# A change to a kernel

A Trainium2 kernel in raw Bass. Each change is traced through the code before it is run; then its result is given, and at the end why.

## The inputs

From the reference program:

~~~python
kernel_name = 'mk_adj_resnorm_d1_adj_256_bc86ed'
_drawn_inputs = setup_inputs
def setup_inputs(seed: int = 0):
    np.random.seed(seed)
    _w = jnp.asarray
    def _rec_inputs():
        import jax
        import jax.numpy as jnp
        _gk = jax.random.key(seed)
        x = -0.0005146 + 1 * jax.random.normal(jax.random.fold_in(_gk, 1), (8, 2048, 256), jnp.float32)
        _a = jax.random.bernoulli(jax.random.fold_in(_gk, 2), 0.00390625, (8, 2048, 2048))
        _a = jnp.logical_or(_a, jnp.swapaxes(_a, -1, -2))
        _a = jnp.logical_or(_a, jnp.eye(2048, dtype=bool))
        adj = _a.astype(jnp.int32)
        return x, adj
    x, adj = _rec_inputs()
    def _L0_gnn_setup():
        import jax, jax.numpy as jnp
        import numpy as np
        B, N, C, OUT, S = (4, 2048, 256, 256, 25)
        DENSITY = 0.008
        key = jax.random.key(seed)
        kA, kX, kW = jax.random.split(key, 3)
        A = jax.random.bernoulli(kA, DENSITY, (B, N, N)).astype(jnp.int32)
        X = jax.random.normal(kX, (B, N, C), dtype=jnp.float32)
        W = jax.random.normal(kW, (2 * C, OUT), dtype=jnp.float32) * np.float32(1.0 / np.sqrt(2 * C))
        b = jnp.zeros((OUT,), dtype=jnp.float32)
        return {'A': A, 'X': X, 'W': W, 'b': b}
    _L0_gnn_all = _L0_gnn_setup()
    _L0_gnn_in = {k: v for k, v in _L0_gnn_all.items() if k in ('W', 'b', )}
    del _L0_gnn_all
    return {
        "x": x,
        "adj": adj,
        "L0_gnn_W": _L0_gnn_in["W"],
        "L0_gnn_b": _L0_gnn_in["b"],
    }
def setup_inputs(seed=0):
    import zlib
    import numpy as np
    out = dict(_drawn_inputs(seed))
    spreads = {'L0_gnn_b': (0.0, 0.1)}
    factors = {}
    for name, (base, spread) in spreads.items():
        noise = np.random.default_rng([zlib.crc32(name.encode()), seed]).standard_normal(out[name].shape)
        drawn = base * np.exp(spread * noise) if base else spread * noise
        out[name] = jnp.asarray(drawn.astype(out[name].dtype))
    for name, factor in factors.items():
        out[name] = (out[name] * factor).astype(out[name].dtype)
    return out
~~~

## The kernel

This version passes the check below. Parts that the changes do not touch are left out, as marked.

~~~python
from contextlib import ExitStack
import concourse.bass as bass
from concourse import mybir
from concourse.alu_op_type import AluOpType as ALU
P = 128
S = 25
MADE = 36
TOP = 32
U = 4
PEELED = 3
L = 2
GB = 1
G = 10
RG = -(-G // 8)
EPS = 1e-5
BIG = 3.0e38
CODE = 64
ECAP = 64
ACT = mybir.ActivationFunctionType
F32 = mybir.dt.float32
BF16 = mybir.dt.bfloat16
I32 = mybir.dt.int32
AX_X = mybir.AxisListType.X
AX_XY = mybir.AxisListType.XY
def build(nc: bass.Bass, x: bass.AP, adj: bass.AP, w: bass.AP, bias: bass.AP, out: bass.AP):
    B, N, C = x.shape
    OUT = w.shape[1]
    NT = B * N // P
    KB = N // P
    KC = C // P
    NQ = KB // 4
    W8 = P // 8
    NW = KB * W8
    NCH = L * KB // GB // 4
    TURNS = KB // U
    LAST = NT + 8
# ... lines 37 to 39 left out
    with ExitStack() as ctx:
        def sb(name, shape, dt=F32):
            return ctx.enter_context(nc.sbuf_tensor(name, shape, dt))
        def pb(name, shape, dt=F32):
            return ctx.enter_context(nc.psum_tensor(name, shape, dt))
        def sem(name):
            return ctx.enter_context(nc.semaphore(name))
        def sems(name, n):
            return [sem(f"{name}{k}") for k in range(n)]
# ... lines 49 to 52 left out
        half = sb("half", [P, P], BF16)
        rank_bias = sb("rank_bias", [P, GB])
        left_band = sb("left_band", [P, KB + P], BF16)
        spread = sb("spread", [P, KB, P], BF16)
        in_all_row = sb("in_all_row", [P, 1], BF16)
        word_of = sb("word_of", [P, W8 + 1], BF16)
        key_base = sb("key_base", [P, KB, W8])
        bits = sb("bits", [P, 8], I32)
        idx_base = sb("idx_base", [P, NT])
        ones = sb("ones", [P, P])
        zeros = sb("zeros", [P, 1])
        eps_sb = sb("eps_sb", [P, 1])
        kept_edge = sb("kept_edge", [P, 1])
        ecap_sb = sb("ecap_sb", [P, 1])
        w_sb = sb("w_sb", [P, 2 * KC, OUT])
        bias_sb = sb("bias_sb", [1, OUT])
# ... lines 69 to 72 left out
        kept = sb("kept", [P, KB, P], BF16)
        rank = sb("rank", [P, KB, P], BF16)
        pick = sb("pick", [P, 2, L, KB, P], BF16)
        rest = sb("rest", [P, KB, P], BF16)
# ... lines 77 to 80 left out
        x_sb = sb("x_sb", [P, U, C])
        key = sb("key", [P, KB, W8])
        words = sb("words", [P, 8 * RG])
        words_i = sb("words_i", [P, 8 * RG], I32)
        shifted = sb("shifted", [P, 8 * RG, 8], I32)
        word_place = sb("word_place", [P, 8 * RG], I32)
        cand = sb("cand", [P, 8 * RG, 8])
        found = sb("found", [P, 8 * RG])
        missing = sb("missing", [P, 8 * RG])
        idx = sb("idx", [P, 2, 8 * RG], I32)
        rows = sb("rows", [P, 2, G + NCH, C])
        crowded = sb("crowded", [P, 4])
        above = sb("above", [P, 4])
        row_max = sb("row_max", [P, C])
        least = sb("least", [P, 1])
        doubt = sb("doubt", [P, 2, U])
        again = sb("again", [1, 2], I32)
        agg = sb("agg", [P, U, C])
# ... lines 99 to 101 left out
        filled = sb("filled", [P, TOP])
        idx_all = sb("idx_all", [P, TOP], I32)
# ... lines 104 to 111 left out
        scale = sb("scale", [P, 2, 2])
# ... lines 113 to 115 left out
        ORDER = ("mask0", "mask1", "hT", "row0", "row1", "row2", "row3", "group0", "group1", "group2", "group3", "y")
        bank = {name: ps_work[k % 3] for k, name in enumerate(ORDER)}
        ps_mask = [bank[f"mask{h}"][:].bitcast(BF16).rearrange("p (k r) -> p k r", k=8) for h in range(2)]
        ps_row = [bank[f"row{q}"][:].rearrange("p (k r) -> p k r", k=4) for q in range(NQ)]
        ps_group = [bank[f"group{q}"][:].rearrange("p (k r) -> p k r", k=4) for q in range(NQ)]
        ps_hT = bank["hT"][:].rearrange("p (k r) -> p k r", k=4)
        ps_y = bank["y"][:, 0:OUT]
        ps_misc = pb("ps_misc", [P, 512])
        n_words = KB * (W8 + 1)
        ps_words = ps_misc[:, 0:n_words].rearrange("p (k w) -> p k w", k=KB)
        ps_left = ps_misc[:, n_words:n_words + P]
        ps_count = ps_misc[:, n_words + P:n_words + P + 1]
        ps_again = ps_misc[0:1, n_words + P + 2:n_words + P + 2 + U]
        adj_in = sems("adj_in", 2)
# ... lines 130 to 146 left out
        pick_done = sem("pick_done")
        words_sum = sem("words_sum")
        words_read = sem("words_read")
        chunk_done = sems("chunk_done", NCH)
        chunk_max = sems("chunk_max", NCH)
        zeroed = sem("zeroed")
        idx_ready = sem("idx_ready")
# ... lines 154 to 175 left out
        dve_step = sem("dve_step")
        pool_step = sem("pool_step")
        block = ctx.enter_context(nc.Block())
        def steps(eng, step, last=LAST):
            for s in range(KB):
                step(s // U, s % U, None)
            with eng.Fori(1, B) as g:
                for u in range(U):
                    step(TURNS * g, u, g)
                with eng.Fori(1, TURNS) as k:
                    for u in range(U):
                        step(TURNS * g + k, u, None)
            for s in range(NT, last):
                step(s // U, s % U, None)
        def flat_steps(eng, step, last=LAST):
            for s in range(PEELED * U):
                step(s // U, s % U)
            with eng.Fori(PEELED, NT // U) as i:
                for u in range(U):
                    step(i, u)
            for s in range(NT, last):
                step(s // U, s % U)
        def lagged(i, u, lag):
            if isinstance(i, int):
                t = U * i + u - lag
                return divmod(t, U) if 0 <= t < NT else None
            return i + (u - lag) // U, (u - lag) % U
        def done(eng, sm, t, ago=0):
            if not isinstance(t, int) or t >= ago:
                eng.wait_ge(sm, t - ago + 1)
        def used(i, u):
            return U // 2 * i + u // 2
        @block.sync
        def _(sp):
            sp.dma_start(w_sb[:], w.rearrange("(k p) o -> p k o", p=P)).then_inc(w_in, 16)
            sp.dma_start(bias_sb[:], bias.rearrange("(a o) -> a o", a=1)).then_inc(w_in, 16)
            sp.dma_start(rows_all[:, 0:KB, :], x[0].rearrange("(k p) c -> p k c", p=P)).then_inc(first_in, 16)
            def load_adj(i, u):
                t, b = U * i + u, u % 2
                done(sp, sign_done, t, 2)
                sp.dma_start(adj_sb[:, b, :], adj_rows[bass.ds(t * P, P), :]).then_inc(adj_in[b], 16)
            def load_piece(i, u):
                t, b = U * i + u, u % 2
                done(sp, parts_done, t, 2)
                sp.dma_start(x_piece[:, b, :], x_rows[bass.ds((t + KB) * P, P), :]).then_inc(piece_in[b], 16)
            def load_x(i, u):
                t = U * i + u
                done(sp, residual_done, t, U)
                sp.dma_start(x_sb[:, u, :], x_rows[bass.ds(t * P, P), :]).then_inc(x_in[u], 16)
            def step(i, u, pieces=True):
                if lagged(i, u, 0):
                    load_adj(i, u)
                    if pieces:
                        load_piece(i, u)
                own = lagged(i, u, 6)
                if own:
                    load_x(*own)
            for s in range(PEELED * U):
                step(s // U, s % U)
            with sp.Fori(PEELED, NT // U - TURNS) as i:
                for u in range(U):
                    step(i, u)
            with sp.Fori(NT // U - TURNS, NT // U) as i:
                for u in range(U):
                    step(i, u, False)
            for s in range(NT, NT + 6):
                step(s // U, s % U, False)
        @block.gpsimd
        def _(pool):
            made = 0
            def then(ins):
                nonlocal made
                made += 1
                ins.then_inc(constants, 1)
                pool.wait_ge(constants, made)
            def select(ap, pattern, op, fill, base=0, cm=0):
                then(pool.affine_select(out=ap, in_=ap, pattern=pattern, compare_op=op, fill=fill, base=base,
                                        channel_multiplier=cm))
# ... lines 254 to 263 left out
            then(pool.memset(spread[:], -1.0))
            select(spread[:], [[-1, KB], [0, P]], ALU.is_equal, 0.0, cm=1)
            then(pool.memset(in_all_row[:], 1.0))
            select(in_all_row[:], [[0, 1]], ALU.is_equal, 0.0, base=-KB, cm=1)
            then(pool.memset(word_of[:, 0:W8], 0.0))
            then(pool.memset(word_of[:, W8:W8 + 1], 1.0))
            for k in range(8):
                select(word_of[:, 0:W8], [[-8, W8]], ALU.not_equal, float(2 ** k), base=-k, cm=1)
            for ap, pattern, base, cm in ((key_base[:], [[-256, NW]], 256 * NW, 0), (bits[:], [[1, 8]], 0, 0),
                                          (idx_base[:], [[N, B], [0, KB]], N, 0),
                                          (rank_bias[:], [[P, GB]], 1, 1)):
                then(pool.iota(ap, pattern=pattern, base=base, channel_multiplier=cm,
                               allow_small_or_imprecise_dtypes=True))
            for ap, value in ((ones[:], 1.0), (zeros[:], 0.0), (eps_sb[:], EPS), (ecap_sb[:], float(ECAP)),
                              (kept_edge[:], S - 4 * CODE - ECAP + 0.5)):
                then(pool.memset(ap, value))
            assert made == MADE, made
            def cut(i, u, k):
                t, b = U * i + u, u % 2
                n = 0
                def then(ins):
                    nonlocal n
                    n += 1
                    ins.then_inc(pool_step, 1)
                    pool.wait_ge(pool_step, n)
                pool.wait_ge(piece_in[b], 16 * (used(i, u) + 1))
# ... lines 290 to 309 left out
            def redo(i):
                pool.wait_ge(again_ready, i + 1)
                pool.sem_inc(redo_begun, 1)
                flag = pool.value_load(again[0:1, 0:1], min_val=0, max_val=U * P)
                with pool.If(flag > 0):
                    for u in range(U):
                        t = U * i + u
                        if u > 0:
                            pool.wait_ge(all_reduced, t)
                            pool.sem_inc(redo_begun, 1)
                        pool.iota(place, pattern=[[-1, N]], base=N, channel_multiplier=0,
                                  allow_small_or_imprecise_dtypes=True).then_inc(place_ready, 1)
                        pool.dma_start(score[:], adj_rows[bass.ds(t * P, P), :]).then_inc(all_adj_in, 16)
                        pool.wait_ge(all_idx_ready, t + 1)
                        pool.sem_inc(redo_begun, 1)
                        for k in range(S):
                            pool.indirect_dma_start(
                                out=rows_all[:, k, :], out_offset=None, in_=x_rows,
                                in_offset=bass.IndirectOffsetOnAxis(ap=idx_all[:, k:k + 1], axis=0),
                            ).then_inc(all_rows_in, 16)
                with pool.Else():
                    pool.inc_swdge_sem([all_adj_in], [16 * U])
                    pool.inc_swdge_sem([all_rows_in], [16 * S * U])
                pool.wait_ge(reviewed, i + 1)
            def step(i, u, k=None, g=0):
                if u == U - 1 and lagged(i, 0, U):
                    redo(i - 1)
                two = lagged(i, u, 2)
                if two:
                    gather(*two)
                if k is not None:
                    if u == 0:
                        pool.wait_ge(xp_ready, g + 1)
                    cut(i, u, k)
# ... lines 344 to 358 left out
        def _(dve):
            dve.wait_ge(constants, MADE)
            dve.tensor_scalar(rank_bias[:], rank_bias[:], 0.5, None, ALU.mult).then_inc(halves, 1)
            n = 0
            def then(ins):
                nonlocal n
                n += 1
                ins.then_inc(dve_step, 1)
                dve.wait_ge(dve_step, n)
            def fresh():
                nonlocal n
                dve.sem_clear(dve_step)
                n = 0
            first = rows_all[:, 0:KB, :]
# ... lines 373 to 380 left out
            def new_parts(g):
                dve.wait_ge(parts_done, KB * g)
                dve.wait_ge(chunk_done[NCH - 1], KB * g)
                then(dve.tensor_copy(xp[:], xp_next[:]))
                dve.sem_inc(xp_ready, 1)
                fresh()
            def selects(i, u):
                t, b = U * i + u, u % 2
                done(dve, rank_done[NQ - 1], t)
                for q in range(L):
                    dve.tensor_scalar(pick[:, b, q, :, :], rank[:], float(CODE + 1 + q), None,
                                      ALU.is_equal).then_inc(dve_step, 1)
                dve.tensor_scalar(rest[:], rank[:], float(CODE + 1 + L), None, ALU.is_ge).then_inc(dve_step, 1)
                nonlocal n
                n += L + 1
                dve.wait_ge(dve_step, n)
                dve.sem_inc(pick_done, 1)
                fresh()
            def extract(i, u):
                t, b = U * i + u, u % 2
                done(dve, words_sum, t)
                then(dve.scalar_tensor_tensor(out=key[:], in0=ps_words[:, :, 0:W8], scalar=0.0, in1=key_base[:],
                                              op0=ALU.is_gt, op1=ALU.mult))
                then(dve.tensor_tensor(key[:], ps_words[:, :, 0:W8], key[:], ALU.add))
                then(dve.tensor_reduce(crowded[:, u:u + 1], ps_words[:, :, W8], AX_X, ALU.add))
                then(dve.tensor_scalar(above[:, u:u + 1], ps_count, float(ECAP - S) - 0.5, None, ALU.is_lt))
                dve.sem_inc(words_read, 1)
                for r in range(RG):
                    eight = words[:, 8 * r:8 * r + 8]
                    then(dve.max(out=eight, in_=key[:]))
                    if r < RG - 1:
                        then(dve.match_replace(out=key[:], in_to_replace=eight, in_values=key[:], imm_value=0.0))
                then(dve.tensor_copy(words_i[:], words[:]))
                shape = (P, 8 * RG, 8)
                then(dve.tensor_tensor(shifted[:], words_i[:].unsqueeze(2).broadcast_to(shape),
                                       bits[:].unsqueeze(1).broadcast_to(shape), ALU.logical_shift_right))
                then(dve.tensor_scalar(shifted[:], shifted[:], 1, None, ALU.bitwise_and))
                then(dve.tensor_scalar(word_place[:], words_i[:], 8, 3, ALU.logical_shift_right,
                                       ALU.logical_shift_left))
                then(dve.tensor_tensor(cand[:], word_place[:].unsqueeze(2).broadcast_to(shape),
                                       bits[:].unsqueeze(1).broadcast_to(shape), ALU.subtract))
                then(dve.tensor_tensor(cand[:], cand[:], shifted[:], ALU.mult))
                for r in range(RG):
                    eight = found[:, 8 * r:8 * r + 8]
                    then(dve.max(out=eight, in_=cand[:]))
                    if r < RG - 1:
                        then(dve.match_replace(out=cand[:], in_to_replace=eight, in_values=cand[:], imm_value=0.0))
                then(dve.tensor_scalar(missing[:], found[:], 0.0, -1.0e6, ALU.is_equal, ALU.mult))
                then(dve.scalar_tensor_tensor(out=found[:], in0=found[:], scalar=idx_base[:, bass.ds(t, 1)],
                                              in1=missing[:], op0=ALU.subtract, op1=ALU.add))
                then(dve.tensor_scalar(idx[:, b, :], found[:], -1.0, None, ALU.mult))
                dve.sem_inc(idx_ready, 1)
                fresh()
            def chunk(i, u, c):
                t, b = U * i + u, u % 2
                done(dve, chunk_done[c], t)
                dve.tensor_reduce(rows[:, b, G + c, :], ps_pick[c % 2][:].rearrange("p o c -> p c o"), AX_X,
                                  ALU.max).then_inc(chunk_max[c], 1)
            def reduce(i, u):
                t, b = U * i + u, u % 2
                dve.wait_ge(rows_in[b], 16 * G * (used(i, u) + 1))
                done(dve, chunk_max[NCH - 1], t)
                done(dve, hT_sum, t, U)
                then(dve.tensor_reduce(row_max[:], rows[:, b, :, :].rearrange("p k c -> p c k"), AX_X, ALU.max))
                dve.sem_inc(reduced, 1)
                then(dve.tensor_scalar(agg[:, u, :], row_max[:], 0.0, None, ALU.max, ALU.min, accum_out=least[:]))
                then(dve.tensor_scalar(crowded[:, u:u + 1], crowded[:, u:u + 1], G + 0.5, None, ALU.is_gt))
                then(dve.scalar_tensor_tensor(out=least[:], in0=least[:], scalar=0.0, in1=above[:, u:u + 1],
                                              op0=ALU.is_le, op1=ALU.mult))
                then(dve.tensor_tensor(doubt[:, 0, u:u + 1], least[:], crowded[:, u:u + 1], ALU.max))
                if u == U - 1:
                    dve.sem_inc(doubt_ready, 1)
                fresh()
            def redo(i, u):
                t = U * i + u
                dve.wait_ge(all_adj_in, 16 * (t + 1))
                dve.wait_ge(place_ready, t + 1)
                then(dve.scalar_tensor_tensor(out=score_f, in0=score[:], scalar=0.0, in1=place,
                                              op0=ALU.not_equal, op1=ALU.mult))
                for r in range(TOP // 8):
                    eight = top[:, 8 * r:8 * r + 8]
                    then(dve.max(out=eight, in_=score_f))
                    if r < TOP // 8 - 1:
                        then(dve.match_replace(out=score_f, in_to_replace=eight, in_values=score_f, imm_value=0.0))
                then(dve.scalar_tensor_tensor(out=filled[:], in0=top[:], scalar=0.0,
                                              in1=top[:, 0:1].broadcast_to((P, TOP)),
                                              op0=ALU.is_equal, op1=ALU.mult))
                then(dve.tensor_tensor(filled[:], filled[:], top[:], ALU.add))
                then(dve.tensor_scalar(filled[:], filled[:], 1.0, -1.0, ALU.max, ALU.mult))
                then(dve.tensor_scalar(floor[:, 0:1], top[:, S:S + 1], 0.0, -BIG, ALU.is_gt, ALU.mult))
                then(dve.tensor_scalar(floor[:, 1:2], top[:, 0:1], 0.0, BIG, ALU.is_gt, ALU.mult))
                then(dve.tensor_scalar(idx_all[:], filled[:], idx_base[:, bass.ds(t, 1)], None, ALU.add))
                dve.sem_inc(all_idx_ready, 1)
                dve.wait_ge(all_rows_in, 16 * S * (t + 1))
                then(dve.tensor_reduce(row_max[:], rows_all[:].rearrange("p k c -> p c k"), AX_X, ALU.max))
                dve.sem_inc(all_reduced, 1)
                then(dve.tensor_scalar(agg[:, u, :], row_max[:], floor[:, 0:1], floor[:, 1:2], ALU.max, ALU.min))
                fresh()
            def review(i):
                dve.wait_ge(again_sum, i + 1)
                then(dve.tensor_reduce(again[:, 0:1], ps_again, AX_X, ALU.max))
                dve.sem_inc(again_ready, 1)
                flag = dve.value_load(again[0:1, 0:1], min_val=0, max_val=U * P)
                fresh()
                with dve.If(flag > 0):
                    for u in range(U):
                        redo(i, u)
                with dve.Else():
                    dve.sem_inc(place_ready, U)
                    dve.sem_inc(all_idx_ready, U)
                    dve.sem_inc(all_reduced, U)
                dve.sem_inc(reviewed, 1)
            def residual(i, u):
# ... lines 494 to 501 left out
                fresh()
            def scales(i, u):
                t, b = U * i + u, u % 2
                done(dve, std_done, t)
                then(dve.reciprocal(scale[:, b, 0:1], std[:, b:b + 1]))
                then(dve.scalar_tensor_tensor(out=scale[:, b, 1:2], in0=mv[:, b, 0:1], scalar=-1.0,
                                              in1=scale[:, b, 0:1], op0=ALU.mult, op1=ALU.mult))
                dve.sem_inc(scale_done, 1)
                fresh()
            def step(i, u, graph):
                one, two, three, eight = (lagged(i, u, k) for k in (1, 2, 3, 8))
                if graph is not None and u == 2:
                    new_parts(graph)
                if eight:
                    residual(*eight)
                if u == U - 1 and lagged(i, 0, U):
                    review(i - 1)
                if two:
                    extract(*two)
                    for c in range(NCH - 2):
                        chunk(*two, c)
                if one:
                    selects(*one)
                if two:
                    for c in range(NCH - 2, NCH):
                        chunk(*two, c)
                if three:
                    reduce(*three)
                if eight:
                    scales(*eight)
            steps(dve, step)
        @block.scalar
        def _(act):
            act.wait_ge(halves, 1)
            def signs(i, u):
                t, b = U * i + u, u % 2
                act.wait_ge(adj_in[b], 16 * (used(i, u) + 1))
                done(act, mask_t[1], t, 1)
                act.activation(sign_sb[:], adj_sb[:, b, :], ACT.Sign).then_inc(sign_done, 1)
            def masks(i, u):
                t = U * i + u
                if not isinstance(t, int) or t > 0:
                    act.wait_ge(rank_sum[NQ - 1], t)
                for h in range(2):
                    done(act, mask_t[h], t)
                    act.activation(mask[:, 8 * h:8 * h + 8, :], ps_mask[h], ACT.Square).then_inc(mask_done[h], 1)
            def lefts(i, u):
                t = U * i + u
                done(act, left_sum, t)
                act.activation(left[:], ps_left, ACT.Relu, scale=-1.0,
                               bias=ecap_sb[:, 0:1]).then_inc(left_done, 1)
            def keeps(i, u):
                t = U * i + u
                for q in range(NQ):
                    done(act, rank_sum[q], t)
                    if q == 0:
                        done(act, code_sum[NQ - 1], t, 1)
                    act.activation(kept[:, 4 * q:4 * q + 4, :], ps_row[q], ACT.Sign, scale=-1.0,
                                   bias=kept_edge[:, 0:1]).then_inc(kept_done[q], 1)
            def ranks(i, u):
                t = U * i + u
                for q in range(NQ):
                    done(act, code_sum[q], t)
                    if q == 0:
                        done(act, pick_done, t, 1)
                    for k in range(GB):
                        last = act.activation(rank[:, 4 * q + k:4 * q + 4:GB, :], ps_group[q][:, k::GB, :],
                                              ACT.Identity, bias=rank_bias[:, k:k + 1])
                        if k == GB - 1:
                            last.then_inc(rank_done[q], 1)
            def zero_rows(i, u):
                t, b = U * i + u, u % 2
                done(act, reduced, t, 2)
                act.activation(rows[:, b, 0:G, :].rearrange("p k c -> p (k c)"), zeros[:].broadcast_to((P, G * C)),
                               ACT.Copy).then_inc(zeroed, 1)
            def columns(i, u):
                t = U * i + u
                done(act, hT_sum, t)
                done(act, y_sum, t, 1)
                act.copy(hT[:], ps_hT).then_inc(hT_done, 1)
            def deviation(i, u):
                t, b = U * i + u, u % 2
                done(act, residual_done, t)
                act.activation(std[:, b:b + 1], mv[:, b, 1:2], ACT.Sqrt, bias=eps_sb[:, 0:1]).then_inc(std_done, 1)
            def normalise(i, u):
                t, b = U * i + u, u % 2
                done(act, scale_done, t)
                if not isinstance(i, int) or U * i + u >= 2:
                    act.wait_ge(out_done[b], 16 * used(i, u))
                act.activation(res[:, b, :], z[:, b, :], ACT.Identity, bias=scale[:, b, 1:2],
                               scale=scale[:, b, 0:1]).then_inc(res_done, 1)
                done(act, res_done, t)
                act.dma_start(out_rows[bass.ds(t * P, P), :], res[:, b, :]).then_inc(out_done[b], 16)
            def step(i, u):
                now, one, two, seven, eight, nine = (lagged(i, u, k) for k in (0, 1, 2, 7, 8, 9))
                if two:
                    zero_rows(*two)
                if one:
                    masks(*one)
                if eight:
                    deviation(*eight)
                if now:
                    signs(*now)
                if one:
                    lefts(*one)
                if seven:
                    columns(*seven)
                if one:
                    keeps(*one)
                    ranks(*one)
                if nine:
                    normalise(*nine)
            flat_steps(act, step, LAST + 1)
            for o in out_done:
                act.wait_ge(o, 16 * NT // 2)
        @block.tensor
        def _(pe):
            pe.wait_ge(constants, MADE)
            pe.wait_ge(w_in, 32)
            pe.wait_ge(xp_ready, 1)
            def flip(i, u):
                t = U * i + u
                done(pe, sign_done, t)
                for h in range(2):
                    done(pe, rank_done[2 + h], t, 1)
                    for k in range(8):
                        c = 8 * h + k
                        last = pe.transpose(ps_mask[h][:, k, :], sign_sb[:, c * P:(c + 1) * P], ident_h[:])
                    last.then_inc(mask_t[h], 1)
            def count_left(i, u):
                t = U * i + u
                done(pe, words_read, t, 1)
                for c in range(KB):
                    if c % 8 == 0:
                        done(pe, mask_done[c // 8], t)
                    last = pe.matmul(ps_left, left_band[:, KB - c:KB - c + P], mask[:, c, :], start=(c == 0), stop=(c == KB - 1))
                last.then_inc(left_sum, 1)
            def rank_in_row(i, u, q):
                t = U * i + u
                if q == 0:
                    done(pe, left_done, t)
                elif q == 2:
                    if not isinstance(t, int) or t >= 6:
                        pe.wait_ge(hT_done, t - 5)
                    else:
                        done(pe, rank_done[1], t, 1)
                elif q == 3:
                    done(pe, kept_done[0], t)
                pe.matmul(ps_row[q], rank_all[:], mask[:, 4 * q:4 * q + 4, :], start=True, stop=False)
                for k in range(4):
                    last = pe.matmul(ps_row[q][:, k, :], spread[:, 4 * q + k, :], left[:], start=False, stop=(k == 3))
                last.then_inc(rank_sum[q], 1)
            def rank_in_group(i, u, q):
                t = U * i + u
                done(pe, kept_done[q], t)
                if q < 3:
                    done(pe, kept_done[q + 1], t)
                else:
                    done(pe, rank_done[0], t)
                last = pe.matmul(ps_group[q], rank_kept[:], kept[:, 4 * q:4 * q + 4, :], start=True, stop=(GB == 1))
                for k in range(1, GB):
                    for j in range(k):
                        for m in range(0, 4, GB):
                            last = pe.matmul(ps_group[q][:, m + k, :], half[:], kept[:, 4 * q + m + j, :],
                                             start=False, stop=True)
                last.then_inc(code_sum[q], 1)
            def word_sums(i, u):
                t = U * i + u
                done(pe, pick_done, t)
                done(pe, left_done, t)
                for c in range(KB):
                    pe.matmul(ps_words[:, c, :], rest[:, c, :], word_of[:], start=True, stop=True)
                pe.matmul(ps_count, left[:], in_all_row[:], start=True, stop=True).then_inc(words_sum, 1)
            def picks(i, u, c):
                t, b = U * i + u, u % 2
                if c < 2:
                    done(pe, chunk_max[NCH - 2 + c], t, 1)
                else:
                    done(pe, chunk_max[c - 2], t)
                for o in range(4):
                    q, grp = divmod(4 * c + o, KB // GB)
                    for k in range(GB):
                        for part in range(3):
                            last = pe.matmul(ps_pick[c % 2][:, o, :], pick[:, b, q, GB * grp + k, :],
                                             xp[:, GB * grp + k, part, :], start=(k == 0 and part == 0),
                                             stop=(k == GB - 1 and part == 2))
                last.then_inc(chunk_done[c], 1)
            def doubts(i):
                pe.wait_ge(doubt_ready, i + 1)
                pe.matmul(ps_again, ones[:, 0:1], doubt[:, 0, :], start=True, stop=True).then_inc(again_sum, 1)
            def turn_h(i, u):
                t = U * i + u
                pe.wait_ge(x_in[u], 16 * (i + 1))
                if u == 0:
                    pe.wait_ge(reviewed, i + 1)
                done(pe, residual_done, t, 1)
                if isinstance(t, int) and t == 0:
                    pe.wait_ge(rank_done[1], 6)
                for c in range(KC):
                    pe.transpose(ps_hT[:, c, :], x_sb[:, u, c * P:(c + 1) * P], ident[:])
                for c in range(KC):
                    last = pe.transpose(ps_hT[:, KC + c, :], agg[:, u, c * P:(c + 1) * P], ident[:])
                last.then_inc(hT_sum, 1)
            def output(i, u):
                t = U * i + u
                done(pe, hT_done, t)
                if not isinstance(t, int) or t + 6 < NT:
                    pe.wait_ge(rank_done[1], t + 7)
                pe.matmul(ps_y, ones[0:1, :], bias_sb[:], start=True, stop=False)
                for c in range(2 * KC):
                    last = pe.matmul(ps_y, hT[:, c, :], w_sb[:, c, :], start=False, stop=(c == 2 * KC - 1))
                last.then_inc(y_sum, 1)
            def step(i, u, graph):
                one, two, seven = (lagged(i, u, k) for k in (1, 2, 7))
                if two:
                    if u == U - 1 and lagged(i, 0, U):
                        pe.wait_ge(again_ready, i)
                    word_sums(*two)
                if one:
                    flip(*one)
                if graph is not None and u == 2:
                    pe.wait_ge(xp_ready, graph + 1)
                for c in range(NCH):
                    eighth = 8 * c // NCH
                    if one and eighth == (0 if NCH < 8 else 1):
                        count_left(*one)
                    if seven and eighth == 2:
                        turn_h(*seven)
                    if one and eighth == (2 if NCH < 8 else 3):
                        rank_in_row(*one, 0)
                        rank_in_row(*one, 1)
                    if one and eighth == 4:
                        rank_in_row(*one, 2)
                        rank_in_row(*one, 3)
                        if NCH < 8:
                            rank_in_group(*one, 0)
                            rank_in_group(*one, 1)
                    if one and eighth == 5:
                        rank_in_group(*one, 0)
                        rank_in_group(*one, 1)
                    if one and eighth == 6:
                        rank_in_group(*one, 2)
                        rank_in_group(*one, 3)
                    if two:
                        picks(*two, c)
                if seven:
                    output(*seven)
                if u == 2 and lagged(i, 0, U):
                    doubts(i - 1)
            steps(pe, step)
_INS = ["x", "adj", "L0_gnn_W", "L0_gnn_b"]
def kernel(**inputs):
# ... lines 754 to 759 left out
    for name in _INS:
        a = _np.ascontiguousarray(inputs[name])
        arrays[f"in_{name}_dram"] = a
        args.append(nc.dram_tensor(f"in_{name}_dram", a.shape, _mybir.dt.from_np(a.dtype), kind="ExternalInput").ap())
    shape = tuple(inputs["x"].shape)
    args.append(nc.dram_tensor("out_0_dram", shape, _mybir.dt.float32, kind="ExternalOutput").ap())
# ... lines 766 to 769 left out
~~~

## The check

Each version is built for the chip and then run in the instruction-level simulator with its race detector on. The run must end, and the outputs must be finite and agree with the reference within bounds. A version can fail by a data race, a semaphore race, a deadlock, NaN or inf, wrong values, a read of memory that it has not written, or a refusal by the build. The simulator fills memory that was never written with NaN and refuses most reads of bytes that still belong to an earlier tile. The race detector takes semaphore waits and drains, with what follows from them, as order. Queue order serves between TensorE's matmuls and transposes, except in the row-tile case below; on another engine it does not order a compute instruction's write after an earlier compute instruction's read, whatever the distance. It also counts as data races, when nothing orders them, two engines on one PSUM bank and 32-partition quadrant, reads included; two matmuls from different row tiles of one tiling mode into one bank and quadrant; and two Pool instructions in which different Q7 cores both read or both write the same 16 partitions, the cores being counted from each operand's start partition. A wait on an engine's compute instruction covers its earlier compute instructions. Most reads of SBUF or PSUM bytes last written under another tensor's name are refused, padding included.

## Change 1, to the kernel above

~~~diff
--- before.py
+++ after.py
@@ -4,17 +4,19 @@
 from concourse.alu_op_type import AluOpType as ALU
 P = 128
 S = 25
-MADE = 36
+MADE = 44
 TOP = 32
 U = 4
 PEELED = 3
 L = 2
-GB = 1
-G = 10
+GB = 2
+G = 15
 RG = -(-G // 8)
 EPS = 1e-5
 BIG = 3.0e38
 CODE = 64
+FLAG_MAX = 1 << 30
+FOUND = 32768.0
 ECAP = 64
 ACT = mybir.ActivationFunctionType
 F32 = mybir.dt.float32
@@ -55,12 +57,14 @@
         left_band = sb("left_band", [P, KB + P], BF16)
         spread = sb("spread", [P, KB, P], BF16)
         in_all_row = sb("in_all_row", [P, 1], BF16)
-        word_of = sb("word_of", [P, W8 + 1], BF16)
+        word_of = sb("word_of", [P, W8], BF16)
         key_base = sb("key_base", [P, KB, W8])
-        bits = sb("bits", [P, 8], I32)
+        bit_value = sb("bit_value", [P, 8], I32)
+        bit_place = sb("bit_place", [P, 8])
         idx_base = sb("idx_base", [P, NT])
         ones = sb("ones", [P, P])
         zeros = sb("zeros", [P, 1])
+        above_edge = sb("above_edge", [P, 1])
         eps_sb = sb("eps_sb", [P, 1])
         kept_edge = sb("kept_edge", [P, 1])
         ecap_sb = sb("ecap_sb", [P, 1])
@@ -82,15 +86,13 @@
         key = sb("key", [P, KB, W8])
         words = sb("words", [P, 8 * RG])
         words_i = sb("words_i", [P, 8 * RG], I32)
-        shifted = sb("shifted", [P, 8 * RG, 8], I32)
+        bit_set = sb("bit_set", [P, 8 * RG, 8], I32)
         word_place = sb("word_place", [P, 8 * RG], I32)
         cand = sb("cand", [P, 8 * RG, 8])
-        found = sb("found", [P, 8 * RG])
-        missing = sb("missing", [P, 8 * RG])
+        found = sb("found", [P, U, 8 * RG])
         idx = sb("idx", [P, 2, 8 * RG], I32)
         rows = sb("rows", [P, 2, G + NCH, C])
-        crowded = sb("crowded", [P, 4])
-        above = sb("above", [P, 4])
+        above = sb("above", [P, U])
         row_max = sb("row_max", [P, C])
         least = sb("least", [P, 1])
         doubt = sb("doubt", [P, 2, U])
@@ -121,7 +123,7 @@
         ps_hT = bank["hT"][:].rearrange("p (k r) -> p k r", k=4)
         ps_y = bank["y"][:, 0:OUT]
         ps_misc = pb("ps_misc", [P, 512])
-        n_words = KB * (W8 + 1)
+        n_words = KB * W8
         ps_words = ps_misc[:, 0:n_words].rearrange("p (k w) -> p k w", k=KB)
         ps_left = ps_misc[:, n_words:n_words + P]
         ps_count = ps_misc[:, n_words + P:n_words + P + 1]
@@ -147,6 +149,7 @@
         pick_done = sem("pick_done")
         words_sum = sem("words_sum")
         words_read = sem("words_read")
+        above_done = sem("above_done")
         chunk_done = sems("chunk_done", NCH)
         chunk_max = sems("chunk_max", NCH)
         zeroed = sem("zeroed")
@@ -265,16 +268,16 @@
             select(spread[:], [[-1, KB], [0, P]], ALU.is_equal, 0.0, cm=1)
             then(pool.memset(in_all_row[:], 1.0))
             select(in_all_row[:], [[0, 1]], ALU.is_equal, 0.0, base=-KB, cm=1)
-            then(pool.memset(word_of[:, 0:W8], 0.0))
-            then(pool.memset(word_of[:, W8:W8 + 1], 1.0))
+            then(pool.memset(word_of[:], 0.0))
             for k in range(8):
-                select(word_of[:, 0:W8], [[-8, W8]], ALU.not_equal, float(2 ** k), base=-k, cm=1)
-            for ap, pattern, base, cm in ((key_base[:], [[-256, NW]], 256 * NW, 0), (bits[:], [[1, 8]], 0, 0),
-                                          (idx_base[:], [[N, B], [0, KB]], N, 0),
+                select(word_of[:], [[-8, W8]], ALU.not_equal, float(2 ** k), base=-k, cm=1)
+                then(pool.memset(bit_value[:, k:k + 1], 2 ** k))
+            for ap, pattern, base, cm in ((key_base[:], [[-256, NW]], 256 * NW, 0), (bit_place[:], [[1, 8]], -int(FOUND), 0),
+                                          (idx_base[:], [[N, B], [0, KB]], N + int(FOUND), 0),
                                           (rank_bias[:], [[P, GB]], 1, 1)):
                 then(pool.iota(ap, pattern=pattern, base=base, channel_multiplier=cm,
                                allow_small_or_imprecise_dtypes=True))
-            for ap, value in ((ones[:], 1.0), (zeros[:], 0.0), (eps_sb[:], EPS), (ecap_sb[:], float(ECAP)),
+            for ap, value in ((ones[:], 1.0), (zeros[:], 0.0), (eps_sb[:], EPS), (above_edge[:], float(ECAP - S)), (ecap_sb[:], float(ECAP)),
                               (kept_edge[:], S - 4 * CODE - ECAP + 0.5)):
                 then(pool.memset(ap, value))
             assert made == MADE, made
@@ -310,7 +313,7 @@
             def redo(i):
                 pool.wait_ge(again_ready, i + 1)
                 pool.sem_inc(redo_begun, 1)
-                flag = pool.value_load(again[0:1, 0:1], min_val=0, max_val=U * P)
+                flag = pool.value_load(again[0:1, 0:1], min_val=0, max_val=FLAG_MAX)
                 with pool.If(flag > 0):
                     for u in range(U):
                         t = U * i + u
@@ -365,6 +368,10 @@
                 n += 1
                 ins.then_inc(dve_step, 1)
                 dve.wait_ge(dve_step, n)
+            def free(ins):
+                nonlocal n
+                n += 1
+                ins.then_inc(dve_step, 1)
             def fresh():
                 nonlocal n
                 dve.sem_clear(dve_step)
@@ -388,22 +395,16 @@
                 t, b = U * i + u, u % 2
                 done(dve, rank_done[NQ - 1], t)
                 for q in range(L):
-                    dve.tensor_scalar(pick[:, b, q, :, :], rank[:], float(CODE + 1 + q), None,
-                                      ALU.is_equal).then_inc(dve_step, 1)
-                dve.tensor_scalar(rest[:], rank[:], float(CODE + 1 + L), None, ALU.is_ge).then_inc(dve_step, 1)
-                nonlocal n
-                n += L + 1
-                dve.wait_ge(dve_step, n)
+                    free(dve.tensor_scalar(pick[:, b, q, :, :], rank[:], float(CODE + 1 + q), None, ALU.is_equal))
+                then(dve.tensor_scalar(rest[:], rank[:], float(CODE + 1 + L), None, ALU.is_ge))
                 dve.sem_inc(pick_done, 1)
                 fresh()
             def extract(i, u):
                 t, b = U * i + u, u % 2
                 done(dve, words_sum, t)
-                then(dve.scalar_tensor_tensor(out=key[:], in0=ps_words[:, :, 0:W8], scalar=0.0, in1=key_base[:],
+                then(dve.scalar_tensor_tensor(out=key[:], in0=ps_words, scalar=0.0, in1=key_base[:],
                                               op0=ALU.is_gt, op1=ALU.mult))
-                then(dve.tensor_tensor(key[:], ps_words[:, :, 0:W8], key[:], ALU.add))
-                then(dve.tensor_reduce(crowded[:, u:u + 1], ps_words[:, :, W8], AX_X, ALU.add))
-                then(dve.tensor_scalar(above[:, u:u + 1], ps_count, float(ECAP - S) - 0.5, None, ALU.is_lt))
+                then(dve.tensor_tensor(key[:], ps_words, key[:], ALU.add))
                 dve.sem_inc(words_read, 1)
                 for r in range(RG):
                     eight = words[:, 8 * r:8 * r + 8]
@@ -412,23 +413,21 @@
                         then(dve.match_replace(out=key[:], in_to_replace=eight, in_values=key[:], imm_value=0.0))
                 then(dve.tensor_copy(words_i[:], words[:]))
                 shape = (P, 8 * RG, 8)
-                then(dve.tensor_tensor(shifted[:], words_i[:].unsqueeze(2).broadcast_to(shape),
-                                       bits[:].unsqueeze(1).broadcast_to(shape), ALU.logical_shift_right))
-                then(dve.tensor_scalar(shifted[:], shifted[:], 1, None, ALU.bitwise_and))
-                then(dve.tensor_scalar(word_place[:], words_i[:], 8, 3, ALU.logical_shift_right,
-                                       ALU.logical_shift_left))
-                then(dve.tensor_tensor(cand[:], word_place[:].unsqueeze(2).broadcast_to(shape),
-                                       bits[:].unsqueeze(1).broadcast_to(shape), ALU.subtract))
-                then(dve.tensor_tensor(cand[:], cand[:], shifted[:], ALU.mult))
+                free(dve.tensor_tensor(bit_set[:], words_i[:].unsqueeze(2).broadcast_to(shape),
+                                       bit_value[:].unsqueeze(1).broadcast_to(shape), ALU.bitwise_and))
+                then(dve.tensor_scalar(word_place[:], words_i[:], -256, None, ALU.bitwise_and))
+                then(dve.scalar_tensor_tensor(out=cand[:], in0=word_place[:].unsqueeze(2).broadcast_to(shape),
+                                              scalar=1.0 / 32.0, in1=bit_place[:].unsqueeze(1).broadcast_to(shape),
+                                              op0=ALU.mult, op1=ALU.subtract))
+                then(dve.scalar_tensor_tensor(out=cand[:], in0=bit_set[:], scalar=0.0, in1=cand[:],
+                                              op0=ALU.is_gt, op1=ALU.mult))
                 for r in range(RG):
-                    eight = found[:, 8 * r:8 * r + 8]
+                    eight = found[:, u, 8 * r:8 * r + 8]
                     then(dve.max(out=eight, in_=cand[:]))
                     if r < RG - 1:
                         then(dve.match_replace(out=cand[:], in_to_replace=eight, in_values=cand[:], imm_value=0.0))
-                then(dve.tensor_scalar(missing[:], found[:], 0.0, -1.0e6, ALU.is_equal, ALU.mult))
-                then(dve.scalar_tensor_tensor(out=found[:], in0=found[:], scalar=idx_base[:, bass.ds(t, 1)],
-                                              in1=missing[:], op0=ALU.subtract, op1=ALU.add))
-                then(dve.tensor_scalar(idx[:, b, :], found[:], -1.0, None, ALU.mult))
+                then(dve.tensor_scalar(idx[:, b, :], found[:, u, :], -1.0, idx_base[:, bass.ds(t, 1)],
+                                       ALU.mult, ALU.add))
                 dve.sem_inc(idx_ready, 1)
                 fresh()
             def chunk(i, u, c):
@@ -444,10 +443,10 @@
                 then(dve.tensor_reduce(row_max[:], rows[:, b, :, :].rearrange("p k c -> p c k"), AX_X, ALU.max))
                 dve.sem_inc(reduced, 1)
                 then(dve.tensor_scalar(agg[:, u, :], row_max[:], 0.0, None, ALU.max, ALU.min, accum_out=least[:]))
-                then(dve.tensor_scalar(crowded[:, u:u + 1], crowded[:, u:u + 1], G + 0.5, None, ALU.is_gt))
+                done(dve, above_done, t)
                 then(dve.scalar_tensor_tensor(out=least[:], in0=least[:], scalar=0.0, in1=above[:, u:u + 1],
                                               op0=ALU.is_le, op1=ALU.mult))
-                then(dve.tensor_tensor(doubt[:, 0, u:u + 1], least[:], crowded[:, u:u + 1], ALU.max))
+                then(dve.tensor_tensor(doubt[:, 0, u:u + 1], least[:], found[:, u, G:G + 1], ALU.max))
                 if u == U - 1:
                     dve.sem_inc(doubt_ready, 1)
                 fresh()
@@ -469,7 +468,7 @@
                 then(dve.tensor_scalar(filled[:], filled[:], 1.0, -1.0, ALU.max, ALU.mult))
                 then(dve.tensor_scalar(floor[:, 0:1], top[:, S:S + 1], 0.0, -BIG, ALU.is_gt, ALU.mult))
                 then(dve.tensor_scalar(floor[:, 1:2], top[:, 0:1], 0.0, BIG, ALU.is_gt, ALU.mult))
-                then(dve.tensor_scalar(idx_all[:], filled[:], idx_base[:, bass.ds(t, 1)], None, ALU.add))
+                then(dve.tensor_scalar(idx_all[:], filled[:], idx_base[:, bass.ds(t, 1)], -FOUND, ALU.add, ALU.add))
                 dve.sem_inc(all_idx_ready, 1)
                 dve.wait_ge(all_rows_in, 16 * S * (t + 1))
                 then(dve.tensor_reduce(row_max[:], rows_all[:].rearrange("p k c -> p c k"), AX_X, ALU.max))
@@ -480,7 +479,7 @@
                 dve.wait_ge(again_sum, i + 1)
                 then(dve.tensor_reduce(again[:, 0:1], ps_again, AX_X, ALU.max))
                 dve.sem_inc(again_ready, 1)
-                flag = dve.value_load(again[0:1, 0:1], min_val=0, max_val=U * P)
+                flag = dve.value_load(again[0:1, 0:1], min_val=0, max_val=FLAG_MAX)
                 fresh()
                 with dve.If(flag > 0):
                     for u in range(U):
@@ -518,17 +517,19 @@
                     review(i - 1)
                 if two:
                     extract(*two)
-                    for c in range(NCH - 2):
+                    for c in range(NCH // 2):
+                        chunk(*two, c)
+                if eight:
+                    scales(*eight)
+                if three:
+                    reduce(*three)
+                if two:
+                    for c in range(NCH // 2, NCH - 1):
                         chunk(*two, c)
                 if one:
                     selects(*one)
                 if two:
-                    for c in range(NCH - 2, NCH):
-                        chunk(*two, c)
-                if three:
-                    reduce(*three)
-                if eight:
-                    scales(*eight)
+                    chunk(*two, NCH - 1)
             steps(dve, step)
         @block.scalar
         def _(act):
@@ -569,6 +570,11 @@
                                               ACT.Identity, bias=rank_bias[:, k:k + 1])
                         if k == GB - 1:
                             last.then_inc(rank_done[q], 1)
+            def aboves(i, u):
+                t = U * i + u
+                done(act, words_read, t)
+                act.activation(above[:, u:u + 1], ps_count, ACT.Relu, scale=-1.0,
+                               bias=above_edge[:, 0:1]).then_inc(above_done, 1)
             def zero_rows(i, u):
                 t, b = U * i + u, u % 2
                 done(act, reduced, t, 2)
@@ -594,23 +600,26 @@
                 act.dma_start(out_rows[bass.ds(t * P, P), :], res[:, b, :]).then_inc(out_done[b], 16)
             def step(i, u):
                 now, one, two, seven, eight, nine = (lagged(i, u, k) for k in (0, 1, 2, 7, 8, 9))
-                if two:
-                    zero_rows(*two)
                 if one:
                     masks(*one)
+                if two:
+                    aboves(*two)
                 if eight:
                     deviation(*eight)
-                if now:
-                    signs(*now)
                 if one:
                     lefts(*one)
                 if seven:
                     columns(*seven)
                 if one:
                     keeps(*one)
-                    ranks(*one)
                 if nine:
                     normalise(*nine)
+                if one:
+                    ranks(*one)
+                if now:
+                    signs(*now)
+                if one:
+                    zero_rows(*one)
             flat_steps(act, step, LAST + 1)
             for o in out_done:
                 act.wait_ge(o, 16 * NT // 2)
@@ -631,6 +640,7 @@
             def count_left(i, u):
                 t = U * i + u
                 done(pe, words_read, t, 1)
+                done(pe, above_done, t, 1)
                 for c in range(KB):
                     if c % 8 == 0:
                         done(pe, mask_done[c // 8], t)
@@ -659,11 +669,10 @@
                 else:
                     done(pe, rank_done[0], t)
                 last = pe.matmul(ps_group[q], rank_kept[:], kept[:, 4 * q:4 * q + 4, :], start=True, stop=(GB == 1))
-                for k in range(1, GB):
-                    for j in range(k):
-                        for m in range(0, 4, GB):
-                            last = pe.matmul(ps_group[q][:, m + k, :], half[:], kept[:, 4 * q + m + j, :],
-                                             start=False, stop=True)
+                more = [(m + k, m + j) for k in range(1, GB) for j in range(k) for m in range(0, 4, GB)]
+                for n, (to, of) in enumerate(more):
+                    last = pe.matmul(ps_group[q][:, to, :], half[:], kept[:, 4 * q + of, :],
+                                     start=False, stop=(n == len(more) - 1))
                 last.then_inc(code_sum[q], 1)
             def word_sums(i, u):
                 t = U * i + u
@@ -722,26 +731,18 @@
                 if graph is not None and u == 2:
                     pe.wait_ge(xp_ready, graph + 1)
                 for c in range(NCH):
-                    eighth = 8 * c // NCH
-                    if one and eighth == (0 if NCH < 8 else 1):
-                        count_left(*one)
-                    if seven and eighth == 2:
-                        turn_h(*seven)
-                    if one and eighth == (2 if NCH < 8 else 3):
-                        rank_in_row(*one, 0)
-                        rank_in_row(*one, 1)
-                    if one and eighth == 4:
-                        rank_in_row(*one, 2)
-                        rank_in_row(*one, 3)
-                        if NCH < 8:
-                            rank_in_group(*one, 0)
-                            rank_in_group(*one, 1)
-                    if one and eighth == 5:
-                        rank_in_group(*one, 0)
-                        rank_in_group(*one, 1)
-                    if one and eighth == 6:
-                        rank_in_group(*one, 2)
-                        rank_in_group(*one, 3)
+                    quarter = c * 4 // NCH if c * 4 % NCH == 0 else None
+                    if quarter == 1:
+                        if one:
+                            count_left(*one)
+                        if seven:
+                            turn_h(*seven)
+                    if quarter == 2 and one:
+                        for q in range(NQ):
+                            rank_in_row(*one, q)
+                    if quarter == 3 and one:
+                        for q in range(NQ):
+                            rank_in_group(*one, q)
                     if two:
                         picks(*two, c)
                 if seven:
~~~

### Trace

1. The hunks, in the diff's order.
 - Constants: MADE 44, GB 2, G 15, plus FLAG_MAX and FOUND. NCH = 2\*16/2/4 = 4 (was 8) and RG stays 2.
 - Tensors: `word_of` narrows to 16 columns. `bit_value`, `bit_place`, `above_edge` and `bit_set` are new. `found` gets U slots. `bits`, `crowded`, `missing` and `shifted` go.
 - PSUM: `n_words` is 256, and the left, count and again columns move down.
 - `above_done` is a new semaphore.
 - Pool constants and the bound of `value_load` change.
 - DVE: `free`, new bit arithmetic in `extract`, `found[:, u, G]` as doubt, and a new step order.
 - ACT: `aboves`, and a new step order.
 - PE: a wait on `above_done`, a rewritten `half` loop, and quarters in place of eighths.

2. Does the assert on `made` hold? The printed old constants are spread 2, in_all_row 2, word_of 2+8, iotas 4 and memsets 5, which is 23 and leaves 13 for the cut lines. The new ones are 2+2+1+16+4+6 = 31, and 31+13 = 44. It holds. The line that fills `half` would be among the cut ones. The unchanged remainder of 13 is consistent with it, but its text is not visible.

3. PSUM layout: words 0..255, left 256..383, count 384, again 386..389, all below 512. `word_of` [P,16] matches `ps_words[:, c, :]`.

4. Arithmetic of `extract`. For node n = 8w+k the key is 256\*(256-w)+bits, at most 65536+255, exact in fp32. AND with -256 gives 256\*(256-w), and /32 gives 2048-8w. Minus `bit_place` = k-32768 gives 34816-n, always positive. With `idx_base` = N(b+1)+32768, idx = -(34816-n)+2048(b+1)+32768 = 2048b+n. Correct. A missing entry has found 0, so idx is at least 34816, beyond the 16384 rows, as the old 1e6 was. The gather's bound lies in cut lines, but both values exceed any bound on those rows.

5. Integer operands: `words_i & bit_value` is int32 on int32. The Trainium skill's page on DVE scalar operands says an immediate is a raw 32-bit pattern in raw-bit mode, so -256 is a mask of the upper 24 bits. The later multiplies convert integers below 2^24. `bit_set` is issued by `free`. The next `then` waits for a count that includes it, and both only read `words_i`, so nothing consumes `bit_set` early.

6. Does doubt still catch overflow? Sixteen distinct nonzero words give at least sixteen set bits, so `found[15]` > 0 exactly when 16 or more exist; 15 are gathered. `above` was count < 38.5, and is now Relu(39-count), positive for the same integers. The flag is at most 128\*34816, about 4.5 million, below 2^30. Redo subtracts FOUND from `idx_base`: (n-2048)+2048(b+1) = 2048b+n. Correct.

7. GB = 2 codes. `kept` is ±1. Block 1 adds `half` times block 0, and its bias is 0.5\*(1+p+128), which turns the sum into a count. `more` is [(1,0),(3,2)]. The first matmul of a group starts over all four blocks, so those columns have their bits set and the next two add. Codes near 64+25 are exact in bf16. Ranks write `4q+k:4q+4:2`, two blocks each, both before `rank_done[q]`. Picks: 4c+o runs 0..15 over divmod 8, so q is 0..1 and grp is 0..7. Each output finishes its six matmuls before the next starts, so a cleared bit harms nothing.

8. Is the shared bank `ps_misc` ordered now that ACT reads `ps_count`? At step s, PE `word_sums(s-2)` raises words_sum. DVE reads it twice under `then` and raises words_read. `aboves` waits `words_read, t`. `count_left(s-1)` waits `above_done, t, 1`, that is tile s-2. `lefts` follows on left_sum, and PE waits left_done before row 0. `doubts` comes after that, at the end of the step. DVE reads again after again_sum, and PE waits `again_ready` before the next `word_sums`. Every pair of engines is ordered.

9. The three work banks: mask0 0, mask1 1, hT 2, row0..3 0,1,2,0, group0..3 1,2,0,1, y 2.
 - Row 0 and row 1 follow left_done, which covers both earlier masks on ACT. Row 2 follows hT_done (t-5), which is tile s-7. Row 3 follows kept_done[0].
 - Groups 0, 1, 2 follow kept_done[1], [2], [3]; group 3 follows rank_done[0].
 - y follows rank_done[1] at t+7; hT follows residual_done(t-1). The next flips follow rank_done[2] and [3].

 All are explicit waits, unaffected by moving the calls.

10. Does the new order deadlock? Middle step s. PE: word_sums(s-2), flip(s-1), picks 0, count_left, turn_h(s-7), picks 1, rows, picks 2, groups, picks 3, output. DVE: residual(s-8), extract, chunks 0,1, scales, reduce(s-3), chunk 2, selects, chunk 3. ACT: masks, aboves, deviation, lefts, columns, keeps, normalise(s-9), ranks, signs, zero_rows(s-1).
 - Picks 0 and 1 need chunk_max[2] and [3] of tile s-3, from step s-1. Picks 2 and 3 need chunks 0 and 1, which are before reduce.
 - Scales needs deviation, which needs residual and the earlier extract; both precede it.
 - Reduce(s-3) needs hT_sum of s-7, issued before picks 1; above_done of s-3, from step s-1; rows from the Pool's step s-1.
 - That gather needs zeroed(s-3), set at ACT's step s-2. Zero_rows(s-1) needs reduced(s-3), reached without any later ACT work.
 - Selects needs groups, before picks 3.

 No cycle.

11. First trips and turns. Tile 0 is zeroed at step 1 with no wait. At s=7, turn_h(0) waits rank_done[1] ≥ 6, tile 5, finished at ACT step 6. At s=4i+6 reduce(4i+3) raises doubt_ready before PE's closing `doubts(i)`. Review(i) at 4i+7 precedes reduce(4i+4), so doubt column 0 is not overwritten early. In the tail, `lagged` gives None for finished lags and the counts stop at NT.

12. Buffer reuse on other engines.
 - `rows[b,0:G]` is zeroed after reduced(t-2), which itself waited for the gather.
 - `idx[b]` is rewritten at step s after reduce(s-4) waited rows_in.
 - `above[u]` is rewritten after words_read(s-2), later than DVE's read of tile s-6.
 - `scale[b]` for s-8 waits std_done(s-8), which is after normalise(s-10) on ACT.
 - `z` in `residual` is partly cut, but normalise only moved earlier.
 - `pick[b]` for s-1 follows chunk_done[3] of s-3. `rest` follows words_sum(s-2).
 - `agg` follows hT_sum(t-4).

13. Space: `rows` grows by 2 KiB per partition and the rest by a few hundred bytes; the total cannot be formed with declarations cut. One semaphore is added and eight disappear with NCH.

14. No printed line yields a failure. The riskiest new access is ACT's read of `ps_count` in the bank PE refills, closed by `done(pe, above_done, t, 1)` on one side and `done(act, words_read, t)` on the other. What remains is the unseen initialisation of `half` and the unseen space total. The forecast is a pass.

Verdict before the run: it passes the check (chance of passing: 86 in 100).

### Result

The version passed the check.

## Why change 1 passed

A near version failed with a data race:

~~~text
PsumBankConflict: PSUM bank conflict (core 0): Activation READ(ps_misc) and the earlier DVE READ(ps_misc) both use PSUM bank 7, partitions 0-31, and nothing orders them: the earlier instruction is DVE instruction #10 and engine Activation is only synchronized with DVE instructions through #9.
[cut]
~~~

From that version to this one:

~~~diff
--- before.py
+++ after.py
@@ -573,5 +573,5 @@
             def aboves(i, u):
                 t = U * i + u
-                done(act, words_sum, t)
+                done(act, words_read, t)
                 act.activation(above[:, u:u + 1], ps_count, ACT.Relu, scale=-1.0,
                                bias=above_edge[:, 0:1]).then_inc(above_done, 1)
@@ -601,8 +601,8 @@
             def step(i, u):
                 now, one, two, seven, eight, nine = (lagged(i, u, k) for k in (0, 1, 2, 7, 8, 9))
+                if one:
+                    masks(*one)
                 if two:
                     aboves(*two)
-                if one:
-                    masks(*one)
                 if eight:
                     deviation(*eight)
~~~

The easiest place to break is `ps_misc`. ScalarE now reads `ps_count` there, while VectorE reads `ps_words` in the same bank.

The check counts two engines on one bank and quadrant as a conflict, reads included. The Trainium skill's PSUM page says ScalarE and VectorE reads collide on the chip too.

`done(act, words_read, t)` keeps them apart. `words_read` rises only after both `ps_words` reads in `extract` have passed the wait in `then`.

In the other direction, `done(pe, above_done, t, 1)` stands in `count_left`. PE cannot refill the bank, issue `doubts` or reach the next `word_sums` until ScalarE's read has ended. VectorE's next reads wait on `again_sum` or `words_sum`, so they inherit that order.

The near version waited on `words_sum`, which PE raises for both readers at once. The message reports Activation READ against DVE READ on bank 7, partitions 0-31, with ScalarE synchronized only through DVE #9 and the conflict at #10. DVE #10 is likely one of the two `ps_words` reads in `extract`; the message does not name it. The edit also put `masks` before `aboves`. That alone supplies no wait for VectorE's reads of the same tile.

The trace in hindsight. The forecast was right. Step 8 decided it: `words_read` before ScalarE's read and `above_done` before PE's refill. Step 14 named the same access as the riskiest.

Step 13 is false in one number: "the rest by a few hundred bytes". By the printed shapes, `found` adds 192, the bit tables 32, `above_edge` 4 and `rank_bias` 4. `missing` takes away 64, `crowded` 16 and `word_of` 2, so the net is 150 bytes per partition. The 2 KiB for `rows` is right.

The other counts hold on recounting: 13+31 = 44 constants, 34816-n, a flag of about 4.5 million, and eight semaphores removed against one added.

Step 2 on `half`, step 4 on the gather's bound, step 10 on the gather's wait for `zeroed`, step 12 on `z` and step 13 on the space total rested on left-out lines. The pass settles those for this build and simulator run only.

To carry over. When one read of a shared PSUM bank moves to another engine, check that it waits for the other reader to finish and not only for the producer, and that the producer's refill waits for the moved read.
